# A change to a kernel

A Trainium2 kernel in raw Bass. Each change is traced through the code before it is run; then its result is given, and at the end why.

## The inputs

From the reference program:

~~~python
kernel_name = 'mk_metaformer_d1_conv_nhwc128_r4_08de2f'
~~~

The reference program's inputs, by name, type and shape:

~~~text
x: float32 [16, 56, 56, 32]
L0_conv_w_qkv: float32 [32, 96]
L0_conv_b_qkv: float32 [96]
L0_conv_w_proj: float32 [32, 32]
L0_conv_b_proj: float32 [32]
L0_conv_rel_table: float32 [169, 4]
L0_ffn_router_w: float32 [32, 8]
L0_ffn_router_b: float32 [8]
L0_ffn_expert_w: float32 [8, 32, 32]
L0_ffn_expert_b: float32 [8, 32]
~~~

## The kernel

This version passes the check below. Parts that the changes do not touch are left out, as marked.

~~~python
from contextlib import ExitStack
import numpy as np
import concourse.bass as bass
from concourse import mybir
F32 = mybir.dt.float32
F32R = mybir.dt.float32r
BF16 = mybir.dt.bfloat16
ALU = mybir.AluOpType
ACT = mybir.ActivationFunctionType
AX = mybir.AxisListType.X
IMAGES, SIDE, C = 16, 56, 32
WS, SHIFT, HEADS = 7, 3, 4
D = C // HEADS
SCALE = float(D) ** -0.5
N = WS * WS
E = 8
UNITS = 16
ROWS = 2 * SIDE
A = 4
Q = 16
TOK = A * WS
COLS = Q * N
HALF = COLS // 2
EVEN = N + 1
PAD = 64
SLOT = 32
HN = HEADS * N
GROUPS = 4
LN1_EPS, LN2_EPS = 1e-6, 1e-5
BELOW_ALL = -3.0e38
ROW_CUTS = ((0, 48), (48, 53), (53, 56))
COL_CUTS = ((0, 25), (25, 28))
TRANSFERS = 2 * len(ROW_CUTS) * len(COL_CUTS)
PRE_FILLS = 12
TOKEN_FILLS = 5
WEIGHT_FILLS = 19
AHEAD = 6
MIX_PRODUCTS = (5, 9, 13, 16)
SHIFT_STEP = 2
TOP2_STEPS = 22
PROBS_STEP = 15
GAP_STEP = 9
NORM1 = ("load", "norm1_center", "norm1_square", "norm1_scale")
PRE_ORDER = ("keep", "xt", "xt", "prepare", "qk", "qk", "qk", "qk", "place", "v", "v", "ob", "ob", "obt", "obt")
LATE = ("replicate", "wt", "mix", "mix_drain", "final", "store")
SIDE_TASKS = {
# ... lines 47 to 53 left out
    (8, 2): [("mix", 10), ("top2", 0)], (9, 0): [("mix", 11)], (9, 1): [("top2", 1)],
    (9, 2): [("mix", 12), ("mix_drain", 0)], (10, 0): [("top2", 2), ("mix", 13)], (10, 1): [("top2", 3), ("ob", 0)],
    (10, 2): [("mix", 14), ("top2_exp", 0)], (11, 0): [("mix", 15), ("top2", 4)], (11, 1): [("ob", 1), ("top2", 5)],
    (11, 2): [("mix", 16)], (12, 0): [("mix_drain", 1), ("top2", 6)], (12, 1): [("obt", 0), ("norm1_center", 0)],
    (12, 2): [("final", 0), ("top2", 7)], (13, 0): [("final", 1)], (13, 1): [("norm1_square", 0)],
    (13, 2): [("obt", 1), ("store", 0)], (14, 0): [("norm1_scale", 0)],
}
class Unit:
    def __init__(self, n, slab, par, number=None):
        self.n, self.slab, self.par = n, slab, par
        self.number = number
    def has_before(self, back):
        return self.number is None or self.number >= back
    def has_after(self):
        return self.number is None or self.number < UNITS - 1
    def after(self):
        return Unit(self.n + 1, None, None)
    def before(self, back):
        return Unit(self.n - back, None, None)
def fixed(n):
    return Unit(n, n // 2, n % 2, n)
def in_loop(it, offset):
    return Unit(it * 2 + offset, it + offset // 2, offset % 2)
def macro_step(older, post, att, ahead, next_unit):
    def side(place):
        for name, i in SIDE_TASKS.get(place, ()):
            unit = (next_unit if name in NORM1 else ahead if name in PRE_ORDER else
                    older if name in LATE else post)
            if unit is not None:
                yield name, unit, i
    for s in range(Q):
        yield "scores", att, s
        yield from side((s, 0))
        unit, q = (att, s + AHEAD) if s + AHEAD < Q else (ahead, s + AHEAD - Q)
        if unit is not None:
            yield "maximum", unit, q
            if q % 4 == 3:
                yield "split", unit, q // 4
        if s % 4 == 1:
            unit = att if s > 1 else post
            if unit is not None:
                yield "invert", unit, 2 * ((s // 4 - 1) % GROUPS) + 1
        yield from side((s, 1))
        yield "pv", att, s
        if s % 4 == SHIFT_STEP:
            g = (s // 4 + 1) % GROUPS
            if g or ahead is not None:
                yield "shift", att if g else ahead, g
        if s % 4 == 0:
            unit = att if s else post
            if unit is not None:
                yield "spread_sums", unit, (s // 4 - 1) % GROUPS
                yield "invert", unit, 2 * ((s // 4 - 1) % GROUPS)
        yield from side((s, 2))
        if s % 4 == 3:
            yield "pv_drain", att, s // 4
def program(eng):
    unit = [fixed(n) for n in range(UNITS)] + [None, None]
    for name in NORM1:
        yield name, unit[0], 0
    for k, name in enumerate(PRE_ORDER):
        yield name, unit[0], PRE_ORDER[:k].count(name)
        if name == "keep":
            yield "load", unit[1], 0
    for name in NORM1[1:]:
        yield name, unit[1], 0
    for q in range(AHEAD):
        yield "maximum", unit[0], q
        if q == 3:
            yield "split", unit[0], 0
    yield "shift", unit[0], 0
    yield from macro_step(None, None, *unit[0:3])
    yield from macro_step(None, *unit[0:4])
    yield from macro_step(*unit[0:5])
    yield from macro_step(*unit[1:6])
    with eng.Fori(0, (UNITS - 6) // 2) as it:
        near = [in_loop(it, 2 + k) for k in range(6)]
        yield from macro_step(*near[0:5])
        yield from macro_step(*near[1:6])
    yield from macro_step(*unit[UNITS - 4:UNITS + 1])
    yield from macro_step(*unit[UNITS - 3:UNITS + 2])
    tasks = [task for place in sorted(SIDE_TASKS) for task in SIDE_TASKS[place]]
    yield "spread_sums", unit[UNITS - 1], GROUPS - 1
    yield "invert", unit[UNITS - 1], 2 * GROUPS - 2
    yield "invert", unit[UNITS - 1], 2 * GROUPS - 1
    for name, i in tasks:
        if name not in NORM1 + PRE_ORDER:
            yield name, unit[UNITS - 2] if name in LATE else unit[UNITS - 1], i
    for name, i in tasks:
        if name in LATE:
            yield name, unit[UNITS - 1], i
def shape_constants():
    jj, ii = np.arange(N) // WS, np.arange(N) % WS
    late = lambda t: (t >= WS - SHIFT).astype(int)
    mask = np.zeros((128, 4, PAD), np.float32)
    for kind in range(4):
        for g in range(2):
            region = late(ii) * (kind & 1) + 2 * late(jj) * ((kind >> 1) & g)
            mask[PAD * g:PAD * g + N, kind, :N] = np.where(region[:, None] != region[None, :], -100.0, 0.0)
    shift_sel = np.zeros((128, 4, 2, 2, PAD), np.float32)
    for part in range(2):
        for q in range(4):
            for a in range(A):
                shift_sel[16 * part + 4 * q + a, q, a // 2, a % 2, :N] = 1.0
    weight_sel = np.zeros((96, 2, A, 4, C), np.float32)
    for part in range(3):
        for a in range(A):
            for e in range(E):
                weight_sel[32 * part + 8 * a + e, e // 4, a, e % 4, :] = 1.0
    first3 = np.zeros((128, 128), np.float32)
    first3[:3] = 1.0
    rank = np.tile(np.arange(E, 0, -1, dtype=np.float32), (128, 1))
    return {
        "ident": np.eye(128, dtype=np.float32), "mask": mask, "rank": rank,
        "identb": np.eye(128, dtype=np.float32), "first3": first3, "shift_sel": shift_sel,
        "weight_sel": weight_sel,
    }
CONST_COLS = {"ident": 128, "mask": 4 * PAD, "rank": E}
CONST_BF16_COLS = {"identb": 128, "first3": 128, "shift_sel": 4 * 2 * 128, "weight_sel": E * 128}
WEIGHT_COLS = {"wq": 128, "wk": 128, "biases": 4, "wv": 4 * C, "w_proj_o": 2 * C, "w_proj_b": 4 * 128,
               "wr": A * E, "rb": E, "bv_raw": C, "eb_raw": 128, "we": 2 * C}
def side_by_side(parts, cols):
    whole = np.zeros((128, sum(cols.values())), np.float32)
    c0 = 0
    for name, n in cols.items():
        flat = parts[name].reshape(parts[name].shape[0], n)
        whole[:flat.shape[0], c0:c0 + n] = flat
        c0 += n
    return whole
def laid_out_weights(w_qkv, b_qkv, w_proj, b_proj, router_w, router_b, expert_w, expert_b):
    zeros = lambda *shape: np.zeros(shape, np.float32)
    wq, wk = zeros(A, C, A, C), zeros(A, C, A, C)
# ... lines 186 to 212 left out
def metaformer_block(nc, x, weights, rel_table, consts, consts_bf16, out):
    with ExitStack() as ctx:
        def sb(name, shape, dt=F32):
            return ctx.enter_context(nc.sbuf_tensor(name, shape, dt))
        def bank(name):
            return ctx.enter_context(nc.psum_tensor(name, [128, 512], F32))
# ... lines 219 to 227 left out
        ident, identb, first3 = part["ident"], part["identb"], part["first3"]
# ... lines 229 to 232 left out
        wq, wk = part["wq"], part["wk"]
# ... lines 234 to 248 left out
        bv = sb("bv", [128, Q, C], BF16)
# ... lines 250 to 255 left out
        xt = sb("xt", [128, Q, WS, WS])
# ... lines 257 to 261 left out
        obt = [sb(f"obt{i}", [128, 2, 8, N]) for i in range(2)]
# ... lines 263 to 282 left out
        ps_max, ps_scores, ps_pv = bank("ps_max"), bank("ps_scores"), bank("ps_pv")
        ps_pre, ps_acc = bank("ps_pre"), bank("ps_acc")
        ps_token, ps_weight = bank("ps_token"), [bank(f"ps_weight{i}") for i in range(2)]
        per_unit = {
            "x_loaded": 16 * TRANSFERS, "x_kept_ready": 16, "out_stored": 16 * TRANSFERS,
            "sum1": 1, "mean1": 1, "centered1": 1, "squared1": 1, "sqsum1": 1, "var1": 1,
            "rstd1": 1, "normed1": 1,
            "sum2": 1, "mean2": 1, "centered2": 1, "squared2": 1, "sqsum2": 1, "var2": 1,
            "rstd2": 1, "normed2": 1,
# ... lines 292 to 302 left out
        def sem(name):
            return ctx.enter_context(nc.semaphore(name))
        x_loaded = sem("x_loaded")
# ... lines 306 to 323 left out
        pre_filled = sem("pre_filled")
        pre_drained = sem("pre_drained")
# ... lines 326 to 328 left out
        max_taken = sem("max_taken")
# ... lines 330 to 361 left out
        def upto(name, unit, i=None):
            k = per_unit[name]
            return unit.n * k + (k if i is None else i + 1)
        def over(s, n):
            return s.unsqueeze(2).to_broadcast([s.shape[0], s.shape[1], n])
        def pieces(dram, tile, unit):
            view = tile.rearrange("p j k c -> p (j k) c")
            for b in range(2):
                for r0, r1 in ROW_CUTS:
                    for c0, c1 in COL_CUTS:
                        h = (r0 + SHIFT) % SIDE
                        w = (TOK * unit.par + c0 + SHIFT) % SIDE
                        yield (view[SIDE * b + r0:SIDE * b + r1, c0:c1, :],
                               dram[unit.slab * 2 + b, h:h + r1 - r0, w:w + c1 - c0, :])
        def rel_loads():
            line = (2 * WS - 1) * HEADS
            for g in range(2):
                for mj in range(WS):
                    row = PAD * g + mj * WS
                    yield (rel_raw[row:row + WS, :, :, :].rearrange("p i j h -> p i (j h)"),
                           bass.AP(rel_table.tensor, rel_table.offset + mj * HEADS, [[line, WS], [line, WS], [1, WS * HEADS]]))
        rel_list = list(rel_loads())
        block = ctx.enter_context(nc.Block())
        @block.sync
        def _(sp):
            def load(v, _):
                if v.has_before(1):
                    sp.wait_ge(centered1, upto("centered1", v.before(1)))
                    sp.wait_ge(x_kept_ready, upto("x_kept_ready", v.before(1)))
                for tile, dram in pieces(x, xin, v):
                    sp.dma_start(tile, dram).then_inc(x_loaded, 16)
            def keep(v, _):
                sp.wait_ge(x_loaded, upto("x_loaded", v))
                if v.has_before(2):
                    sp.wait_ge(token_drained, upto("token_drained", v.before(2), 1))
                sp.dma_start(x_kept[v.par].rearrange("p j k c -> p (j k c)"),
                             xin.rearrange("p j k c -> p (j k c)")).then_inc(x_kept_ready, 16)
            def place(v, _):
                sp.wait_ge(pre_drained, upto("pre_drained", v, 5))
                if v.has_before(2):
                    sp.wait_ge(scores_filled, upto("scores_filled", v.before(2)))
                if v.number == 0:
                    sp.wait_ge(zeroed, 1)
                    sp.wait_ge(zeroed_even, 1)
                if v.number == 1:
                    sp.wait_ge(zeroed_odd, 1)
                for h in range(HEADS):
                    for a in range(A):
                        r = slice(C * a + D * h, C * a + D * h + D)
                        sp.dma_start(qbd[v.par][r, :, h, :], qp[r, :, :]).then_inc(q_placed, 16)
                for a in range(A):
                    r = slice(C * a, C * a + C)
                    sp.dma_start(kz[v.par][r, :, a, :], kp[r, :, :]).then_inc(k_placed, 16)
            def replicate(w, _):
                sp.wait_ge(token_drained, upto("token_drained", w, 3))
                if w.has_before(1):
                    sp.wait_ge(mixed, upto("mixed", w.before(1)))
                for a in range(A):
                    for e in range(4):
                        sp.dma_start(x4[C * e:C * e + C, a, :], x2t[C * a:C * a + C, :]).then_inc(x4_ready, 16)
            def store(w, _):
                sp.wait_ge(weight_drained, upto("weight_drained", w))
                for tile, dram in pieces(out, x2[w.par], w):
                    sp.dma_start(dram, tile).then_inc(out_stored, 16)
            for step, unit, i in program(sp):
                if step == "load":
                    load(unit, i)
                elif step == "keep":
                    keep(unit, i)
                elif step == "place":
                    place(unit, i)
                elif step == "replicate":
                    replicate(unit, i)
                elif step == "store":
                    store(unit, i)
            sp.wait_ge(out_stored, UNITS * per_unit["out_stored"])
        @block.gpsimd
        def _(pool):
            def norm1_center(v, _):
                pool.wait_ge(mean1, upto("mean1", v))
                if v.has_before(1):
                    pool.wait_ge(pre_filled, upto("pre_filled", v.before(1), 1))
                nc.gpsimd.tensor_tensor(
                    xc1[:, :, :, :], xin.rearrange("p j k c -> p k j c"),
                    st1[:, 1, :].rearrange("p (j k) -> p k j", j=A).unsqueeze(3).to_broadcast([ROWS, WS, A, C]),
                    ALU.add).then_inc(centered1, 1)
            def norm1_scale(v, _):
                pool.wait_ge(var1, upto("var1", v))
                nc.gpsimd.tensor_tensor(st1[:, 4, :], st1[:, 3, :], minus_half[:, :], ALU.pow).then_inc(rstd1, 1)
                pool.wait_ge(rstd1, upto("rstd1", v))
                pool.wait_ge(squared1, upto("squared1", v))
                xc = xc1[:, :, :, :].rearrange("p k j c -> p (k j) c")
                nc.gpsimd.tensor_tensor(xc, xc, over(st1[:, 4, :], C), ALU.mult).then_inc(normed1, 1)
            def norm2_center(w, _):
                pool.wait_ge(mean2, upto("mean2", w))
                if w.has_before(1):
                    pool.wait_ge(token_filled, upto("token_filled", w.before(1), 3))
                nc.gpsimd.tensor_tensor(
                    xc2[:, :, :, :], x2[w.par].rearrange("p j k c -> p k j c"),
                    st2[:, 1, :].rearrange("p (j k) -> p k j", j=A).unsqueeze(3).to_broadcast([ROWS, WS, A, C]),
                    ALU.add).then_inc(centered2, 1)
            def norm2_scale(w, _):
                pool.wait_ge(var2, upto("var2", w))
                nc.gpsimd.tensor_tensor(st2[:, 4, :], st2[:, 3, :], minus_half[:, :], ALU.pow).then_inc(rstd2, 1)
                pool.wait_ge(rstd2, upto("rstd2", w))
                pool.wait_ge(squared2, upto("squared2", w))
                xc = xc2[:, :, :, :].rearrange("p k j c -> p (k j) c")
                nc.gpsimd.tensor_tensor(xc, xc, over(st2[:, 4, :], C), ALU.mult).then_inc(normed2, 1)
            def invert(u, i):
                g, half = divmod(i, 2)
                quads = slice(2 * half, 2 * half + 2)
                pool.wait_ge(sums_inverted, upto("sums_inverted", u, i))
                pool.wait_ge(pv_drained, upto("pv_drained", u, g))
                if i == 0:
                    if u.has_before(1):
                        pool.wait_ge(projected, upto("projected", u.before(1), 1))
                nc.gpsimd.tensor_tensor(
                    on[:, :, 4 * g + 2 * half:4 * g + 2 * half + 2, :], oe[g % 2][:, quads, :, :].rearrange("p q s n -> p s q n"),
                    rz[g % 2][:, quads, :, :].rearrange("p q s n -> p s q n"), ALU.mult).then_inc(o_normed, 1)
            at = [0]
            def link(ins, w):
                ins.then_inc(top2_step, 1)
                pool.wait_ge(top2_step, upto("top2_step", w, at[0]))
                at[0] += 1
# ... lines 486 to 527 left out
        def _(act):
            def norm1_square(v, _):
                if v.has_before(3):
                    act.wait_ge(sqsum2, upto("sqsum2", v.before(3)))
                else:
                    if v.has_before(1):
                        act.wait_ge(sqsum1, upto("sqsum1", v.before(1)))
                act.wait_ge(centered1, upto("centered1", v))
                nc.scalar.activation(sq[:, :, :, :], xc1[:, :, :, :], ACT.Square).then_inc(squared1, 1)
            def norm2_square(w, _):
                if w.number is None or w.number + 2 < UNITS:
                    act.wait_ge(sqsum1, upto("sqsum1", Unit(w.n + 2, None, None)))
                else:
                    act.wait_ge(sqsum2, upto("sqsum2", w.before(1)))
                act.wait_ge(centered2, upto("centered2", w))
                nc.scalar.activation(sq[:, :, :, :], xc2[:, :, :, :], ACT.Square).then_inc(squared2, 1)
            def xt_drain(v, i):
                act.wait_ge(pre_filled, upto("pre_filled", v, i))
                k0, k1 = (0, 4) if i == 0 else (4, 7)
                if i == 0:
                    if v.has_before(1):
                        act.wait_ge(pre_filled, upto("pre_filled", v.before(1), 7))
                nc.scalar.copy(xt[:, :, k0:k1, :].rearrange("p q k i -> p k q i"),
                                    ps_pre[:, 0:(k1 - k0) * ROWS].rearrange("p (k q i) -> p k q i", q=Q, i=WS)).then_inc(pre_drained, 1)
            def qk_drain(v, i):
                act.wait_ge(pre_filled, upto("pre_filled", v, 2 + i))
                src = ps_pre[:, 0:HALF].rearrange("p (q n) -> p q n", n=N)
                if i < 2:
                    if v.has_before(1):
                        act.wait_ge(q_placed, upto("q_placed", v.before(1)))
                    ins = nc.scalar.activation(qp[:, 8 * i:8 * i + 8, :], src, ACT.Identity,
                                               bias=biases[:, 3:4], scale=SCALE)
                else:
                    if v.has_before(1):
                        act.wait_ge(k_placed, upto("k_placed", v.before(1)))
                    ins = nc.scalar.activation(kp[:, 8 * (i - 2):8 * (i - 2) + 8, 0:N], src, ACT.Identity,
                                               bias=biases[:, 1:2])
                ins.then_inc(pre_drained, 1)
            def v_drain(v, i):
                act.wait_ge(pre_filled, upto("pre_filled", v, 6 + i))
                if v.has_before(2):
                    act.wait_ge(pv_done, upto("pv_done", v.before(2)))
                if v.number == 1:
                    act.wait_ge(odd_v_zeroed, 2)
                for g in range(2):
                    r = slice(PAD * g, PAD * g + N)
                    ins = nc.scalar.copy(
                        vb[v.par][r, 8 * i:8 * i + 8, :, :, D * g:D * g + D].rearrange("p q s h d -> p (q s h) d"),
                        ps_pre[r, :].rearrange("p (t d) -> p t d", d=D))
                ins.then_inc(pre_drained, 1)
            def ob_drain(v, i):
                act.wait_ge(pre_filled, upto("pre_filled", v, 8 + i))
                if i == 0:
                    if v.has_before(1):
                        act.wait_ge(pre_filled, upto("pre_filled", v.before(1)))
                for p in range(2):
                    ins = nc.scalar.copy(obs[:, :, :, i, p, :].rearrange("p i b s -> p b i s"),
                                         ps_pre[:, 256 * p:256 * p + 256].rearrange("p (b i s) -> p b i s", b=2, s=16))
                ins.then_inc(pre_drained, 1)
            def obt_drain(v, i):
                act.wait_ge(pre_filled, upto("pre_filled", v, 10 + i))
                if i == 0:
                    if v.has_before(2):
                        act.wait_ge(projected, upto("projected", v.before(2), 1))
                nc.scalar.copy(
                    obt[v.par][:, :, 4 * i:4 * i + 4, :].rearrange("p s i n -> p i s n"),
                    ps_pre[:, :].rearrange("p (i s n) -> p i s n", s=2, n=PAD)[:, :, :, 0:N]).then_inc(pre_drained, 1)
            def shift_drain(u, g):
                act.wait_ge(shift_turned, upto("shift_turned", u, g))
                if g >= 2:
                    act.wait_ge(scores_filled, upto("scores_filled", u, 4 * (g - 2) + 3))
                else:
                    if u.has_before(1):
                        act.wait_ge(scores_filled, upto("scores_filled", u.before(1), 4 * (g + 2) + 3))
                if u.number == 0 and g == 1:
                    act.wait_ge(zeroed_odd, 1)
                nc.scalar.copy(mr[g % 2][0:32, :], ps_scores[0:32, 0:HN // 2].bitcast(BF16)).then_inc(shift_rows_ready, 1)
            def exponentials(u, q):
                act.wait_ge(scores_filled, upto("scores_filled", u, q))
                if q >= 2:
                    act.wait_ge(pv_done, upto("pv_done", u, q - 2))
                else:
                    if u.has_before(1):
                        act.wait_ge(pv_done, upto("pv_done", u.before(1), q + Q - 2))
                nc.scalar.activation(pt[q % 2][:, :, :, :].rearrange("p s h n -> p (s h n)"),
                                          ps_scores[:, 0:2 * HN], ACT.Exp).then_inc(probs_ready, 1)
            def pv_drain(u, g):
                act.wait_ge(pv_done, upto("pv_done", u, 4 * g + 3))
                if g >= 2:
                    act.wait_ge(o_normed, upto("o_normed", u, 2 * (g - 2) + 1))
                else:
                    if u.has_before(1):
                        act.wait_ge(o_normed, upto("o_normed", u.before(1), 2 * (g + 2) + 1))
                nc.scalar.copy(oe[g % 2][:, :, :, :].rearrange("p q s n -> p (q s n)"), ps_pv[:, 0:HALF]).then_inc(pv_drained, 1)
            def y_drain(w, b):
                act.wait_ge(projected, upto("projected", w, b))
                if b == 0:
                    if w.has_before(2):
                        act.wait_ge(weight_filled, upto("weight_filled", w.before(2)))
                    elif w.has_before(1):
                        act.wait_ge(token_filled, upto("token_filled", w.before(1), 1))
                nc.scalar.activation(
                    ym[:, :, SIDE * b:SIDE * b + SIDE].rearrange("p k (i j) -> p i k j", j=WS),
                    ps_acc[:, 0:HALF].rearrange("p (i k j) -> p i k j", k=WS, j=WS), ACT.Identity,
                    bias=biases[:, 2:3]).then_inc(y_drained, 1)
            def x2t_drain(w, i):
                act.wait_ge(token_filled, upto("token_filled", w, 2 + i))
                if i == 0:
                    if w.has_before(1):
                        act.wait_ge(x4_ready, upto("x4_ready", w.before(1)))
                c0, c1 = (0, 4 * ROWS) if i == 0 else (4 * ROWS, COLS)
                nc.scalar.copy(x2t[:, c0:c1], ps_token[:, 0:c1 - c0]).then_inc(token_drained, 1)
            def top2_exp(w, _):
                act.wait_ge(top2_step, upto("top2_step", w, GAP_STEP))
                nc.scalar.activation(top[:, 3, :], top[:, 2, :], ACT.Exp).then_inc(gap_exp, 1)
            def wt_drain(w, _):
                act.wait_ge(weight_filled, upto("weight_filled", w, 0))
                nc.scalar.copy(wt[:, :], ps_weight[0][0:96, 0:COLS // 2].bitcast(BF16)).then_inc(weight_drained, 1)
            def mix_drain(w, half):
                act.wait_ge(mixed, upto("mixed", w, 2 * half + 1))
                if half == 0:
                    if w.has_after():
                        act.wait_ge(token_filled, upto("token_filled", w.after(), 1))
                    else:
                        act.wait_ge(weight_filled, upto("weight_filled", w.before(1)))
                nc.scalar.copy(ym[:, :, :].rearrange("p k r -> p (k r)")[:, HALF * half:HALF * half + HALF],
                                    ps_acc[:, 0:HALF]).then_inc(sum_drained, 1)
            act.dma_start(const_tile[:, :], consts).then_inc(consts_loaded, 16)
            act.dma_start(weight_tile[:, :], weights).then_inc(weights_loaded, 16)
            act.dma_start(const_bf16_tile[:, :], consts_bf16).then_inc(weights_loaded, 16)
            act.wait_ge(rel_zeroed, 1)
            for dst, src in rel_list:
                act.dma_start(dst, src).then_inc(rel_loaded, 16)
            for step, unit, i in program(act):
                if step == "norm1_square":
                    norm1_square(unit, i)
                elif step == "norm2_square":
                    norm2_square(unit, i)
                elif step == "prepare" and unit.number == 0:
                    act.wait_ge(weights_ready, 1)
                elif step == "xt":
# ... lines 669 to 694 left out
        def _(dve):
            def norm1_center(v, _):
                dve.wait_ge(x_loaded, upto("x_loaded", v))
                if v.has_before(1):
                    dve.wait_ge(centered1, upto("centered1", v.before(1)))
                nc.vector.tensor_reduce(st1[:, 0, :], xin.rearrange("p j k c -> p (j k) c"), AX, ALU.add).then_inc(sum1, 1)
                dve.wait_ge(sum1, upto("sum1", v))
                nc.vector.tensor_scalar(st1[:, 1, :], st1[:, 0, :], -1.0 / C, None, ALU.mult).then_inc(mean1, 1)
            def norm1_scale(v, _):
                dve.wait_ge(squared1, upto("squared1", v))
                if v.has_before(1):
                    dve.wait_ge(normed1, upto("normed1", v.before(1)))
                nc.vector.tensor_reduce(st1[:, 2, :], sq[:, :, :, :].rearrange("p k j c -> p (k j) c"), AX, ALU.add).then_inc(sqsum1, 1)
                dve.wait_ge(sqsum1, upto("sqsum1", v))
                nc.vector.tensor_scalar(st1[:, 3, :], st1[:, 2, :], 1.0 / C, LN1_EPS, ALU.mult, ALU.add).then_inc(var1, 1)
            def norm2_center(w, _):
                dve.wait_ge(token_drained, upto("token_drained", w, 1))
                if w.has_before(1):
                    dve.wait_ge(centered2, upto("centered2", w.before(1)))
                nc.vector.tensor_reduce(st2[:, 0, :], x2[w.par].rearrange("p j k c -> p (j k) c"), AX, ALU.add).then_inc(sum2, 1)
                dve.wait_ge(sum2, upto("sum2", w))
                nc.vector.tensor_scalar(st2[:, 1, :], st2[:, 0, :], -1.0 / C, None, ALU.mult).then_inc(mean2, 1)
            def norm2_scale(w, _):
                dve.wait_ge(squared2, upto("squared2", w))
                if w.has_before(1):
                    dve.wait_ge(normed2, upto("normed2", w.before(1)))
                nc.vector.tensor_reduce(st2[:, 2, :], sq[:, :, :, :].rearrange("p k j c -> p (k j) c"), AX, ALU.add).then_inc(sqsum2, 1)
                dve.wait_ge(sqsum2, upto("sqsum2", w))
                nc.vector.tensor_scalar(st2[:, 3, :], st2[:, 2, :], 1.0 / C, LN2_EPS, ALU.mult, ALU.add).then_inc(var2, 1)
            def maximum(u, q):
                dve.wait_ge(max_filled, upto("max_filled", u, q))
                nc.vector.tensor_reduce(
                    mx[(q // 4) % 2][:, :, q % 4, :],
                    ps_max[0:2 * N, 0:2 * A * EVEN].rearrange("p (s a m) -> p s a m", s=2, a=A)[:, :, :, 0:N], AX, ALU.max).then_inc(max_taken, 1)
            def split(u, g):
                m = mx[g % 2].rearrange("p s q a -> p s (q a)")
                hi, lo = ms[g % 2][:, :, 0, :], ms[g % 2][:, :, 1, :]
                dve.wait_ge(max_taken, upto("max_taken", u, 4 * g + 3))
                if g >= 2:
                    dve.wait_ge(shift_turned, upto("shift_turned", u, g - 2))
                else:
                    if u.has_before(1):
                        dve.wait_ge(shift_turned, upto("shift_turned", u.before(1), g + 2))
                nc.vector.tensor_scalar(hi, m, -1.0, None, ALU.mult).then_inc(shift_rounded, 1)
                dve.wait_ge(shift_rounded, upto("shift_rounded", u, g))
                nc.vector.scalar_tensor_tensor(out=lo, in0=m, scalar=-1.0, in1=hi, op0=ALU.mult,
                                                    op1=ALU.subtract).then_inc(shift_split, 1)
            def spread_sums(u, g):
                dve.wait_ge(pv_drained, upto("pv_drained", u, g))
                if g >= 2:
                    dve.wait_ge(o_normed, upto("o_normed", u, 2 * (g - 2) + 1))
                else:
                    if u.has_before(1):
                        dve.wait_ge(o_normed, upto("o_normed", u.before(1), 2 * (g + 2) + 1))
                nc.vector.memset(waited[:, :], 0.0)
                nc.vector.stream_shuffle(rz[g % 2][:, :, :, :].rearrange("p q s n -> p (q s n)"),
                                         oe[g % 2][:, :, :, :].rearrange("p q s n -> p (q s n)"),
                                         [16 + k % 16 for k in range(SLOT)]).then_inc(sums_spread, 1)
            def invert(u, i):
                g, half = divmod(i, 2)
                dve.wait_ge(sums_spread, upto("sums_spread", u, g))
                sums = rz[g % 2][:, 2 * half:2 * half + 2, :, :].rearrange("p q s n -> p (q s n)")
                nc.vector.reciprocal(sums, sums).then_inc(sums_inverted, 1)
            def residual(w, i):
                dve.wait_ge(token_filled, upto("token_filled", w, i))
                dve.wait_ge(x_kept_ready, upto("x_kept_ready", w))
                k0, k1 = (0, 4) if i == 0 else (4, 7)
                if i == 0:
                    if w.has_before(2):
                        dve.wait_ge(out_stored, upto("out_stored", w.before(2)))
                nc.vector.tensor_tensor(
                    x2[w.par][:, :, k0:k1, :].rearrange("p j k c -> p k j c"),
                    ps_token[0:ROWS, 0:(k1 - k0) * 128].rearrange("p (k j c) -> p k j c", j=A, c=C),
                    x_kept[w.par][:, :, k0:k1, :].rearrange("p j k c -> p k j c"), ALU.add).then_inc(token_drained, 1)
            def router(w, _):
                dve.wait_ge(token_filled, upto("token_filled", w, 4))
                nc.vector.tensor_tensor(
                    logits[:, :, :], ps_token[0:ROWS, 0:TOK * E].rearrange("p (t e) -> p t e", e=E),
                    rb[:, :].unsqueeze(1).to_broadcast([ROWS, TOK, E]), ALU.add).then_inc(token_drained, 1)
            at = [0]
            def link(ins, w):
                ins.then_inc(top2_step, 1)
                dve.wait_ge(top2_step, upto("top2_step", w, at[0]))
                at[0] += 1
            def at_largest(w, vals, m):
                link(nc.vector.tensor_reduce(top[:, m, :], vals, AX, ALU.max), w)
                link(nc.vector.tensor_tensor(tmp[:, :, :], vals, over(top[:, m, :], E), ALU.is_equal), w)
                link(nc.vector.tensor_tensor(tmp[:, :, :], tmp[:, :, :],
                                             rank[:, :].unsqueeze(1).to_broadcast([ROWS, TOK, E]), ALU.mult), w)
            def first_of_them(w, r, pick):
                link(nc.vector.tensor_reduce(top[:, r, :], tmp[:, :, :], AX, ALU.max), w)
                link(nc.vector.tensor_tensor(pick, tmp[:, :, :], over(top[:, r, :], E), ALU.is_equal), w)
# ... lines 787 to 827 left out
            def final(w, i):
                dve.wait_ge(weight_filled, upto("weight_filled", w, 17 + i))
                k0, k1 = (0, 4) if i == 0 else (4, 7)
                tokens = x2[w.par][:, :, k0:k1, :].rearrange("p j k c -> p k j c")
                nc.vector.tensor_tensor(
                    tokens, ps_weight[(17 + i) % 2][0:ROWS, 0:(k1 - k0) * 128].rearrange("p (k j c) -> p k j c", j=A, c=C),
                    tokens, ALU.add).then_inc(weight_drained, 1)
            V = nc.vector
            def ones(buf):
                for g in range(2):
                    ins = V.memset(buf[PAD * g:PAD * g + N, :, :, :, 16 + D * g:16 + D * g + D].rearrange(
                        "p q s h t -> p (q s h) t"), 1.0)
                return ins
            count = [0]
            def chain(ins):
                ins.then_inc(weight_step, 1)
                count[0] += 1
                dve.wait_ge(weight_step, count[0])
            def prepare():
                dve.wait_ge(weights_loaded, 32)
                dve.wait_ge(consts_loaded, 16)
# ... lines 849 to 879 left out
            for step, unit, i in program(dve):
# ... lines 881 to 910 left out
                elif step == "final":
                    final(unit, i)
        @block.tensor
        def _(pe):
            mm = nc.tensor.matmul
            def xt_turn(v, i):
                if i or v.has_before(1):
                    pe.wait_ge(pre_drained, upto("pre_drained", v, i - 1))
                pe.wait_ge(normed1, upto("normed1", v))
                for k in range(*((0, 4) if i == 0 else (4, 7))):
                    ins = nc.tensor.transpose(ps_pre[:, (k % 4) * ROWS:(k % 4) * ROWS + ROWS],
                                              xc1[:, k, :, :].rearrange("p j c -> p (j c)"), ident[0:ROWS, 0:ROWS])
                ins.then_inc(pre_filled, 1)
            def qk(v, i):
                pe.wait_ge(pre_drained, upto("pre_drained", v, 1 + i))
                b = i % 2
                mm(ps_pre[:, 0:HALF], (wq if i < 2 else wk)[:, :],
                        xt[:, 8 * b:8 * b + 8, :, :].rearrange("p q k i -> p (q k i)"), start=True, stop=True).then_inc(pre_filled, 1)
            def v_products(v, i):
                pe.wait_ge(pre_drained, upto("pre_drained", v, 5 + i))
                mm(ps_pre[:, :], first3[:, :], bv[:, :, :].rearrange("p q c -> p (q c)"), start=True, stop=False,
                   skip_group_check=True)
                for q in range(8):
                    keys = xt[:, 8 * i + q, :, :].rearrange("p k i -> p (k i)")
                    for g in range(2):
                        ins = mm(ps_pre[PAD * g:PAD * g + N, 64 * q:64 * q + 64], keys,
                                 wv[:, g, :, :].rearrange("p s c -> p (s c)"), start=False,
                                 stop=(q == 7), skip_group_check=True)
                ins.then_inc(pre_filled, 1)
            def ob(v, i):
                pe.wait_ge(pre_drained, upto("pre_drained", v, 7 + i))
                for hh in range(2):
                    h = 2 * hh + i
                    for p in range(2):
                        for last_row in range(2):
                            kind = last_row + 2 * (v.par and p)
                            w0, w1 = (WS, WS + 1) if last_row else (0, WS)
                            dst = ps_pre[PAD * hh:PAD * hh + PAD, 256 * p:256 * p + 256].rearrange(
                                "p (b i s) -> p b i s", b=2, s=16)[:, :, w0:w1, :]
                            src = vb[v.par][:, :, p, h, 0:16].rearrange("p (b i) s -> p b i s", b=2)[:, :, w0:w1, :]
                            ins = mm(dst, bt[:, h, kind, :], src, start=True, stop=True)
                ins.then_inc(pre_filled, 1)
            def ob_turn(v, i):
                pe.wait_ge(pre_drained, upto("pre_drained", v, 9 + i))
                for k in range(4):
                    ins = nc.tensor.transpose(ps_pre[:, 128 * k:128 * k + 128],
                                              obs[:, 4 * i + k, :, :, :, :].rearrange("p b h s t -> p (b h s t)"),
                                              ident[:, :])
                ins.then_inc(pre_filled, 1)
            def max_scores(u, q):
                if q or u.has_before(1):
                    pe.wait_ge(max_taken, upto("max_taken", u, q - 1))
                if q == 0:
                    pe.wait_ge(q_placed, upto("q_placed", u))
                    pe.wait_ge(k_placed, upto("k_placed", u))
                for s in range(2):
                    ins = mm(ps_max[0:2 * N, A * EVEN * s:A * EVEN * s + A * EVEN],
                             qbd[u.par][:, q, 2 * s:2 * s + 2, :].rearrange("p h n -> p (h n)").bitcast(F32R),
                             kz[u.par][:, q, :, 0:EVEN].bitcast(F32R), start=True, stop=True)
                ins.then_inc(max_filled, 1)
            def shift_turn(u, g):
                pe.wait_ge(shift_split, upto("shift_split", u, g))
                for s in range(2):
                    ins = nc.tensor.transpose(
                        ps_scores[0:32, :].bitcast(BF16)[:, 2 * N * s:2 * N * s + 2 * N],
                        ms[g % 2][:, s, :, :].rearrange("p k r -> p (k r)"), identb[0:2 * N, 0:2 * N])
                ins.then_inc(shift_turned, 1)
# ... lines 978 to 1004 left out
            def y(w, b):
# ... lines 1006 to 1021 left out
                ins.then_inc(projected, 1)
            def turn_back(bank, i):
                for k in range(*((0, 4) if i == 0 else (4, 7))):
                    ins = nc.tensor.transpose(bank[0:ROWS, (k % 4) * 128:(k % 4) * 128 + 128], ym[:, k, :],
                                              ident[:, :])
                return ins
            def back(w, i):
                pe.wait_ge(y_drained, upto("y_drained", w))
                if i or w.has_before(1):
                    pe.wait_ge(token_drained, upto("token_drained", w, i - 1))
                turn_back(ps_token, i).then_inc(token_filled, 1)
            def x2t_turn(w, i):
                pe.wait_ge(token_drained, upto("token_drained", w, 1 + i))
                pe.wait_ge(normed2, upto("normed2", w))
                for k in range(*((0, 4) if i == 0 else (4, 7))):
                    ins = nc.tensor.transpose(ps_token[:, (k % 4) * ROWS:(k % 4) * ROWS + ROWS],
                                              xc2[:, k, :, :].rearrange("p j c -> p (j c)"), ident[0:ROWS, 0:ROWS])
                ins.then_inc(token_filled, 1)
            def router(w, _):
                pe.wait_ge(token_drained, upto("token_drained", w, 3))
                for k in range(WS):
                    ins = mm(ps_token[0:ROWS, 32 * k:32 * k + 32], x2t[:, ROWS * k:ROWS * k + ROWS],
                             wr[:, :, :].rearrange("p a e -> p (a e)"), start=True, stop=True)
                ins.then_inc(token_filled, 1)
            def wt_turn(w, _):
                if w.has_before(1):
                    pe.wait_ge(weight_drained, upto("weight_drained", w.before(1)))
                pe.wait_ge(top2_step, upto("top2_step", w))
                for k in range(WS):
                    ins = nc.tensor.transpose(ps_weight[0][0:96, :].bitcast(BF16)[:, ROWS * k:ROWS * k + ROWS],
                                              w_parts[:, k, :, :].rearrange("p t e -> p (t e)"),
                                              identb[0:ROWS, 0:ROWS])
                ins.then_inc(weight_filled, 1)
            def mix(w, i):
                if i < 16:
# ... lines 1057 to 1061 left out
                    mm(ps_weight[(1 + i) % 2][:, 0:HALF], weight_sel[:, eh, a, :], wt[:, HALF * half:HALF * half + HALF],
                            start=True, stop=True).then_inc(weight_filled, 1)
                if i not in MIX_PRODUCTS:
                    return
# ... lines 1066 to 1082 left out
            def final(w, i):
                pe.wait_ge(sum_drained, upto("sum_drained", w))
                pe.wait_ge(weight_drained, upto("weight_drained", w, 15 + i))
                turn_back(ps_weight[(17 + i) % 2], i).then_inc(weight_filled, 1)
# ... lines 1087 to 1122 left out
def kernel(x, L0_conv_w_qkv, L0_conv_b_qkv, L0_conv_w_proj, L0_conv_b_proj, L0_conv_rel_table,
# ... lines 1124 to 1138 left out
    args = [nc.dram_tensor(name, a.shape, mybir.dt.from_np(a.dtype), kind="ExternalInput").ap()
            for name, a in arrays.items()]
    args.append(nc.dram_tensor("out", (IMAGES, SIDE, SIDE, C), F32, kind="ExternalOutput").ap())
# ... lines 1142 to 1144 left out
~~~

## The check

Each version is built for the chip and then run in the instruction-level simulator with its race detector on. The run must end, and the outputs must be finite and agree with the reference within bounds. A version can fail by a data race, a semaphore race, a deadlock, NaN or inf, wrong values, a read of memory that it has not written, or a refusal by the build. The simulator fills memory that was never written with NaN and refuses most reads of bytes that still belong to an earlier tile. The race detector takes semaphore waits and drains, with what follows from them, as order. Queue order serves between TensorE's matmuls and transposes, except in the row-tile case below; on another engine it does not order a compute instruction's write after an earlier compute instruction's read, whatever the distance. It also counts as data races, when nothing orders them, two engines on one PSUM bank and 32-partition quadrant, reads included; two matmuls from different row tiles of one tiling mode into one bank and quadrant; and two Pool instructions in which different Q7 cores both read or both write the same 16 partitions, the cores being counted from each operand's start partition. A wait on an engine's compute instruction covers its earlier compute instructions. Most reads of SBUF or PSUM bytes last written under another tensor's name are refused, padding included.

## Change 1, to the kernel above

~~~diff
--- before.py
+++ after.py
@@ -58,6 +58,11 @@
     (12, 2): [("final", 0), ("top2", 7)], (13, 0): [("final", 1)], (13, 1): [("norm1_square", 0)],
     (13, 2): [("obt", 1), ("store", 0)], (14, 0): [("norm1_scale", 0)],
 }
+PROLOGUE = tuple((0, name) for name in NORM1 + ("keep",)) + ((1, "load"),) + tuple(
+    (0, name) for name in ("xt", "xt", "prepare", "qk", "qk", "qk", "qk", "place", "v", "v")) + (
+    (1, "norm1_center"), (0, "ob"), (0, "ob"), (1, "norm1_square"), (0, "obt"), (0, "obt"), (1, "norm1_scale")) + tuple(
+    (0, "maximum") for _ in range(AHEAD))
+TAIL = ((0, 6), (1, 2), (0, 2), (1, 2), (0, 3), (1, 1), (0, 3), (1, 1), (0, 3), (1, 1), (0, 7), (1, 12), (2, 24))
 class Unit:
     def __init__(self, n, slab, par, number=None):
         self.n, self.slab, self.par = n, slab, par
@@ -109,17 +114,12 @@
             yield "pv_drain", att, s // 4
 def program(eng):
     unit = [fixed(n) for n in range(UNITS)] + [None, None]
-    for name in NORM1:
-        yield name, unit[0], 0
-    for k, name in enumerate(PRE_ORDER):
-        yield name, unit[0], PRE_ORDER[:k].count(name)
-        if name == "keep":
-            yield "load", unit[1], 0
-    for name in NORM1[1:]:
-        yield name, unit[1], 0
-    for q in range(AHEAD):
-        yield "maximum", unit[0], q
-        if q == 3:
+    seen = []
+    for n, name in PROLOGUE:
+        k = seen.count((n, name))
+        seen.append((n, name))
+        yield name, unit[n], k
+        if name == "maximum" and k == 3:
             yield "split", unit[0], 0
     yield "shift", unit[0], 0
     yield from macro_step(None, None, *unit[0:3])
@@ -136,12 +136,14 @@
     yield "spread_sums", unit[UNITS - 1], GROUPS - 1
     yield "invert", unit[UNITS - 1], 2 * GROUPS - 2
     yield "invert", unit[UNITS - 1], 2 * GROUPS - 1
-    for name, i in tasks:
-        if name not in NORM1 + PRE_ORDER:
-            yield name, unit[UNITS - 2] if name in LATE else unit[UNITS - 1], i
-    for name, i in tasks:
-        if name in LATE:
-            yield name, unit[UNITS - 1], i
+    late = [task for task in tasks if task[0] in LATE]
+    rest = [task for task in tasks if task[0] not in NORM1 + PRE_ORDER + LATE]
+    chains = [[(name, unit[UNITS - 2], i) for name, i in late], [(name, unit[UNITS - 1], i) for name, i in rest],
+              [(name, unit[UNITS - 1], i) for name, i in late]]
+    for chain, count in TAIL:
+        for _ in range(count):
+            yield chains[chain].pop(0)
+    assert not any(chains)
 def shape_constants():
     jj, ii = np.arange(N) // WS, np.arange(N) % WS
     late = lambda t: (t >= WS - SHIFT).astype(int)
@@ -381,6 +383,13 @@
                     yield (rel_raw[row:row + WS, :, :, :].rearrange("p i j h -> p i (j h)"),
                            bass.AP(rel_table.tensor, rel_table.offset + mj * HEADS, [[line, WS], [line, WS], [1, WS * HEADS]]))
         rel_list = list(rel_loads())
+        def pre_bank(v, fill):
+            return ps_token if v.number == 0 and fill % 2 else ps_pre
+        def pre_free(v, fill):
+            operands = (-1, -1, 1, 1, 1, 1, 1, 1, 7, 7, 9, 9)[fill]
+            return max(operands, fill - 2) if v.number == 0 else fill - 1
+        def max_bank(u, q):
+            return ps_token if u.number == 0 and q < AHEAD and q % 2 else ps_max
         block = ctx.enter_context(nc.Block())
         @block.sync
         def _(sp):
@@ -548,10 +557,10 @@
                     if v.has_before(1):
                         act.wait_ge(pre_filled, upto("pre_filled", v.before(1), 7))
                 nc.scalar.copy(xt[:, :, k0:k1, :].rearrange("p q k i -> p k q i"),
-                                    ps_pre[:, 0:(k1 - k0) * ROWS].rearrange("p (k q i) -> p k q i", q=Q, i=WS)).then_inc(pre_drained, 1)
+                                    pre_bank(v, i)[:, 0:(k1 - k0) * ROWS].rearrange("p (k q i) -> p k q i", q=Q, i=WS)).then_inc(pre_drained, 1)
             def qk_drain(v, i):
                 act.wait_ge(pre_filled, upto("pre_filled", v, 2 + i))
-                src = ps_pre[:, 0:HALF].rearrange("p (q n) -> p q n", n=N)
+                src = pre_bank(v, 2 + i)[:, 0:HALF].rearrange("p (q n) -> p q n", n=N)
                 if i < 2:
                     if v.has_before(1):
                         act.wait_ge(q_placed, upto("q_placed", v.before(1)))
@@ -573,7 +582,7 @@
                     r = slice(PAD * g, PAD * g + N)
                     ins = nc.scalar.copy(
                         vb[v.par][r, 8 * i:8 * i + 8, :, :, D * g:D * g + D].rearrange("p q s h d -> p (q s h) d"),
-                        ps_pre[r, :].rearrange("p (t d) -> p t d", d=D))
+                        pre_bank(v, 6 + i)[r, :].rearrange("p (t d) -> p t d", d=D))
                 ins.then_inc(pre_drained, 1)
             def ob_drain(v, i):
                 act.wait_ge(pre_filled, upto("pre_filled", v, 8 + i))
@@ -582,7 +591,7 @@
                         act.wait_ge(pre_filled, upto("pre_filled", v.before(1)))
                 for p in range(2):
                     ins = nc.scalar.copy(obs[:, :, :, i, p, :].rearrange("p i b s -> p b i s"),
-                                         ps_pre[:, 256 * p:256 * p + 256].rearrange("p (b i s) -> p b i s", b=2, s=16))
+                                         pre_bank(v, 8 + i)[:, 256 * p:256 * p + 256].rearrange("p (b i s) -> p b i s", b=2, s=16))
                 ins.then_inc(pre_drained, 1)
             def obt_drain(v, i):
                 act.wait_ge(pre_filled, upto("pre_filled", v, 10 + i))
@@ -591,7 +600,7 @@
                         act.wait_ge(projected, upto("projected", v.before(2), 1))
                 nc.scalar.copy(
                     obt[v.par][:, :, 4 * i:4 * i + 4, :].rearrange("p s i n -> p i s n"),
-                    ps_pre[:, :].rearrange("p (i s n) -> p i s n", s=2, n=PAD)[:, :, :, 0:N]).then_inc(pre_drained, 1)
+                    pre_bank(v, 10 + i)[:, :].rearrange("p (i s n) -> p i s n", s=2, n=PAD)[:, :, :, 0:N]).then_inc(pre_drained, 1)
             def shift_drain(u, g):
                 act.wait_ge(shift_turned, upto("shift_turned", u, g))
                 if g >= 2:
@@ -656,6 +665,7 @@
             act.dma_start(weight_tile[:, :], weights).then_inc(weights_loaded, 16)
             act.dma_start(const_bf16_tile[:, :], consts_bf16).then_inc(weights_loaded, 16)
             act.wait_ge(rel_zeroed, 1)
+            act.wait_ge(x_loaded, per_unit["x_loaded"])
             for dst, src in rel_list:
                 act.dma_start(dst, src).then_inc(rel_loaded, 16)
             for step, unit, i in program(act):
@@ -725,7 +735,7 @@
                 dve.wait_ge(max_filled, upto("max_filled", u, q))
                 nc.vector.tensor_reduce(
                     mx[(q // 4) % 2][:, :, q % 4, :],
-                    ps_max[0:2 * N, 0:2 * A * EVEN].rearrange("p (s a m) -> p s a m", s=2, a=A)[:, :, :, 0:N], AX, ALU.max).then_inc(max_taken, 1)
+                    max_bank(u, q)[0:2 * N, 0:2 * A * EVEN].rearrange("p (s a m) -> p s a m", s=2, a=A)[:, :, :, 0:N], AX, ALU.max).then_inc(max_taken, 1)
             def split(u, g):
                 m = mx[g % 2].rearrange("p s q a -> p s (q a)")
                 hi, lo = ms[g % 2][:, :, 0, :], ms[g % 2][:, :, 1, :]
@@ -914,57 +924,63 @@
         def _(pe):
             mm = nc.tensor.matmul
             def xt_turn(v, i):
-                if i or v.has_before(1):
+                if v.has_before(1):
                     pe.wait_ge(pre_drained, upto("pre_drained", v, i - 1))
                 pe.wait_ge(normed1, upto("normed1", v))
                 for k in range(*((0, 4) if i == 0 else (4, 7))):
-                    ins = nc.tensor.transpose(ps_pre[:, (k % 4) * ROWS:(k % 4) * ROWS + ROWS],
+                    ins = nc.tensor.transpose(pre_bank(v, i)[:, (k % 4) * ROWS:(k % 4) * ROWS + ROWS],
                                               xc1[:, k, :, :].rearrange("p j c -> p (j c)"), ident[0:ROWS, 0:ROWS])
                 ins.then_inc(pre_filled, 1)
             def qk(v, i):
-                pe.wait_ge(pre_drained, upto("pre_drained", v, 1 + i))
+                pe.wait_ge(pre_drained, upto("pre_drained", v, pre_free(v, 2 + i)))
                 b = i % 2
-                mm(ps_pre[:, 0:HALF], (wq if i < 2 else wk)[:, :],
+                mm(pre_bank(v, 2 + i)[:, 0:HALF], (wq if i < 2 else wk)[:, :],
                         xt[:, 8 * b:8 * b + 8, :, :].rearrange("p q k i -> p (q k i)"), start=True, stop=True).then_inc(pre_filled, 1)
             def v_products(v, i):
-                pe.wait_ge(pre_drained, upto("pre_drained", v, 5 + i))
-                mm(ps_pre[:, :], first3[:, :], bv[:, :, :].rearrange("p q c -> p (q c)"), start=True, stop=False,
+                pe.wait_ge(pre_drained, upto("pre_drained", v, pre_free(v, 6 + i)))
+                bank = pre_bank(v, 6 + i)
+                mm(bank[:, :], first3[:, :], bv[:, :, :].rearrange("p q c -> p (q c)"), start=True, stop=False,
                    skip_group_check=True)
                 for q in range(8):
                     keys = xt[:, 8 * i + q, :, :].rearrange("p k i -> p (k i)")
                     for g in range(2):
-                        ins = mm(ps_pre[PAD * g:PAD * g + N, 64 * q:64 * q + 64], keys,
+                        ins = mm(bank[PAD * g:PAD * g + N, 64 * q:64 * q + 64], keys,
                                  wv[:, g, :, :].rearrange("p s c -> p (s c)"), start=False,
                                  stop=(q == 7), skip_group_check=True)
                 ins.then_inc(pre_filled, 1)
             def ob(v, i):
-                pe.wait_ge(pre_drained, upto("pre_drained", v, 7 + i))
+                pe.wait_ge(pre_drained, upto("pre_drained", v, pre_free(v, 8 + i)))
                 for hh in range(2):
                     h = 2 * hh + i
                     for p in range(2):
                         for last_row in range(2):
                             kind = last_row + 2 * (v.par and p)
                             w0, w1 = (WS, WS + 1) if last_row else (0, WS)
-                            dst = ps_pre[PAD * hh:PAD * hh + PAD, 256 * p:256 * p + 256].rearrange(
+                            dst = pre_bank(v, 8 + i)[PAD * hh:PAD * hh + PAD, 256 * p:256 * p + 256].rearrange(
                                 "p (b i s) -> p b i s", b=2, s=16)[:, :, w0:w1, :]
                             src = vb[v.par][:, :, p, h, 0:16].rearrange("p (b i) s -> p b i s", b=2)[:, :, w0:w1, :]
                             ins = mm(dst, bt[:, h, kind, :], src, start=True, stop=True)
                 ins.then_inc(pre_filled, 1)
             def ob_turn(v, i):
-                pe.wait_ge(pre_drained, upto("pre_drained", v, 9 + i))
+                pe.wait_ge(pre_drained, upto("pre_drained", v, pre_free(v, 10 + i)))
                 for k in range(4):
-                    ins = nc.tensor.transpose(ps_pre[:, 128 * k:128 * k + 128],
+                    ins = nc.tensor.transpose(pre_bank(v, 10 + i)[:, 128 * k:128 * k + 128],
                                               obs[:, 4 * i + k, :, :, :, :].rearrange("p b h s t -> p (b h s t)"),
                                               ident[:, :])
                 ins.then_inc(pre_filled, 1)
             def max_scores(u, q):
-                if q or u.has_before(1):
+                if u.number == 0 and q < AHEAD:
+                    if q >= 2:
+                        pe.wait_ge(max_taken, upto("max_taken", u, q - 2))
+                    elif q == 1:
+                        pe.wait_ge(pre_drained, upto("pre_drained", u))
+                else:
                     pe.wait_ge(max_taken, upto("max_taken", u, q - 1))
                 if q == 0:
                     pe.wait_ge(q_placed, upto("q_placed", u))
                     pe.wait_ge(k_placed, upto("k_placed", u))
                 for s in range(2):
-                    ins = mm(ps_max[0:2 * N, A * EVEN * s:A * EVEN * s + A * EVEN],
+                    ins = mm(max_bank(u, q)[0:2 * N, A * EVEN * s:A * EVEN * s + A * EVEN],
                              qbd[u.par][:, q, 2 * s:2 * s + 2, :].rearrange("p h n -> p (h n)").bitcast(F32R),
                              kz[u.par][:, q, :, 0:EVEN].bitcast(F32R), start=True, stop=True)
                 ins.then_inc(max_filled, 1)
~~~

### Trace

1. Hunks in diff order.
 - `PROLOGUE` and `TAIL` tables are added.
 - `program` runs the prologue from the table. Unit 1's `norm1_center`, `norm1_square` and `norm1_scale` move between unit 0's `v`, `ob` and `obt`.
 - The tail is cut into three chains: late of 14, rest of 15, late of 15.
 - `pre_bank`, `pre_free` and `max_bank` put unit 0's odd fills, and its odd maxima below 6, into `ps_token`.
 - The five kinds of ACT drain read `pre_bank`.
 - ACT waits for `x_loaded` 192 before the rel loads.
 - The DVE `maximum` reads `max_bank`.
 - PE fills write `pre_bank`, with waits from `pre_free`. `xt_turn` loses its wait between the fills of unit 0. `max_scores` gets new waits.

2. Prologue order. Does it yield the same steps? Unit 0 gives load, three norms, keep, two xt, prepare, four qk, place, two v, two ob, two obt and six maxima. Unit 1 gives load and three norms. `seen.count` gives qk 0..3 and maximum 0..5, and `split` follows k = 3. The set is complete.

3. Could the earlier unit 1 norms block?
 - DVE `norm1_center(1)` waits for `x_loaded` 384. SP's `load(1)` needs `centered1` 1 and `x_kept_ready` 16, both from steps placed earlier.
 - Pool waits for `mean1` 2 and `pre_filled` 2. The latter needs `normed1` 1, earlier on Pool.
 - ACT's `norm1_square(1)` waits for `sqsum1` 1 and `centered1` 2, then continues to `obt_drain`.
 - PE's obt waits for `pre_drained` 10, which the two ob drains give before ACT reaches the square.
 No cycle appears.

4. Data of those moved norms. Pool overwrites `xc1` after `pre_filled` 2, so both transpose groups have finished reading it. `sq` is rewritten after `sqsum1` 1. `st1` column 1 is rewritten after DVE waits for `centered1` 1. `xin` is reloaded only after `x_kept_ready`. Each reuse has its wait.

5. ACT's added wait: could different increments meet 192? Unit 0 sends 12 DMAs of 16, exactly 192. Unit 1's DMAs follow SP's `keep`, which waits for the full 192, and then `x_kept_ready`. The first 192 can come only from unit 0. SP's load(0) waits for nothing, so ACT cannot block it.

6. Fills of unit 0 by hand, with the `pre_drained` value waited for.
 - Fill 0 goes to ps_pre and fill 1 to ps_token, with no drain wait and no earlier printed use.
 - Fills 2 and 3: max(1, 0) and max(1, 1) give value 2. Both halves of `xt` are written and both banks are free.
 - Fill 4 waits for 3, so fill 2 is drained. Fill 5 waits for 4, so fill 3 is drained.
 - Fill 6 waits for 5 and fill 7 for 6.
 - Fills 8 and 9 wait for 8, so both `vb` halves are drained as well as fills 6 and 7.
 - Fills 10 and 11 wait for 10, so `obs` is complete and fills 8 and 9 are drained.
 Every fill finds fill − 2 drained, and its operands ready.

7. Does ACT read the bank being filled? `xt_drain`, `qk_drain`, `v_drain`, `ob_drain` and `obt_drain` pass i, 2+i, 6+i, 8+i and 10+i, the same indices as PE. While ACT reads fill f, PE may write at most f+1, in the other bank. PE's matmuls complete in program order, so `pre_filled` value f+1 means fill f is complete.

8. `v_products` fill 7 in ps_token: the first matmul has `start=True` over 128 partitions and 512 columns, clearing the bits of the whole bank, and the rest accumulate in the same `bank`. By the Trainium skill's PSUM page, one such first matmul per bank and quadrant is the sound form. Width is 512 fp32, one bank.

9. Other units. `number` is None in the loop and not 0 elsewhere, so the bank is ps_pre and `pre_free` gives fill − 1: 1+i, 5+i, 7+i and 9+i as before. In `xt_turn`, `v.has_before(1)` is true for all of these, so the wait stays for both i.

10. Maxima of unit 0.
 - q = 0 uses ps_max with the placement waits.
 - q = 1 uses ps_token after `pre_drained` 12, so ACT's read of fill 11 is over.
 - q = 2 waits for `max_taken` 1, which frees ps_max. q = 3 waits for 2, which frees ps_token. q = 4 waits for 3 and q = 5 for 4.
 - q = 6 uses ps_max and waits for 6, so q = 4 is certainly read.
 - q = 15 waits for 15, and unit 1 q = 0 waits for 16.
 DVE selects by the same test. It reads columns 0..399 on 98 partitions, all written by the two matmuls of 200 columns.

11. Who next writes ps_token? `back(0, 0)` waits for `y_drained` and, for w = 0, for no `token_drained`. DVE's read for q = 5 could be open. PE, however, ran `max_scores(0, 6)` first, with `max_taken` ≥ 6, in the first macro step, while `back` of unit 0 comes in a later one. The q = 5 read is closed by that wait.

12. Tail counts. Late: replicate, wt, 17 mix, two mix_drain, two final, store = 24. TAIL chain 0: 6+2+3+3+3+7 = 24, and chain 2 has 24. Rest: two y, two back, three norm2, two x2t, one router, eight top2, one top2_exp = 19. TAIL chain 1: 2+2+1+1+1+12 = 19. The early entries of `SIDE_TASKS` are left out, but the sums agree with the printed fill counts.

13. Tail order, taking replicate and wt ahead of the mixes.
 - Six late steps reach mix 3, then y 0 and y 1.
 - Mix 4 and 5 follow, then back 0 and 1, mixes 6..8 and norm2_center.
 - Next come mixes 9..11, norm2_square, mix 12, mix_drain 0, mix 13 and norm2_scale.
 - The end of chain 0 is mixes 14..16, mix_drain 1, final, store.
 Is ps_acc shared wrongly? The first product is at mix 5, after both y. Its own waits are left out.
 `mix_drain(14, 0)` waits for `token_filled(15, 1)`, and back 1 is placed before it, so no deadlock and no overwrite of `ym`.

14. Remaining tail resources. `y_drain(15)` waits for `weight_filled(13)`, already issued. `residual(15)` waits for `out_stored(13)`. `norm2_square(15)` waits for `sqsum2(14)`. Pool's `norm2_center(15)` waits for `token_filled(14, 3)`. `final(14)` waits for `sum_drained(14)`, whose two drains precede it. `replicate(15)` waits for `mixed(14)`. All producers stand earlier in the new order.

15. PE's and DVE's `prepare`, any bank they use, and the waits inside y, mix and top2 are partly left out; nothing printed puts one in ps_token.

16. Forecast: no printed access is left open. The riskiest is unit 0's borrowing of ps_token up to q = 5, closed toward `back(0, 0)` by `max_scores(0, 6)` waiting for `max_taken` 6, and on entry by `pre_drained` 12. The remaining doubt is the omitted code. A pass is expected.

Verdict before the run: it passes the check (chance of passing: 87 in 100).

### Result

The version passed the check.

## Why change 1 passed

A near version failed with a data race:

~~~text
PsumBankConflict: PSUM bank conflict (core 0): PE WRITE(ps_token) and the earlier Activation READ(ps_token) both use PSUM bank 5, partitions 0-31, and nothing orders them: the earlier instruction is Activation instruction #35 and engine PE is only synchronized with Activation instructions through #32.
Prior Instruction I-1563 : ACT TensorCopy wait:S[pre_filled]>=12 out=[dt.float32@obt0_set+196:[[784, 128], [49, 4], [392, 2], [1, 49]]] in=[dt.float32@ps_token_set:[[512, 128], [64, 8], [1, 49]]]  update:S[pre_drained]++1
[cut]
~~~

From that version to this one:

~~~diff
--- before.py
+++ after.py
@@ -63,5 +63,5 @@
     (1, "norm1_center"), (0, "ob"), (0, "ob"), (1, "norm1_square"), (0, "obt"), (0, "obt"), (1, "norm1_scale")) + tuple(
     (0, "maximum") for _ in range(AHEAD))
-TAIL = ((0, 8), (1, 2), (0, 2), (1, 2), (0, 3), (1, 1), (0, 3), (1, 1), (0, 3), (1, 1), (0, 5), (1, 12), (2, 24))
+TAIL = ((0, 6), (1, 2), (0, 2), (1, 2), (0, 3), (1, 1), (0, 3), (1, 1), (0, 3), (1, 1), (0, 7), (1, 12), (2, 24))
 class Unit:
     def __init__(self, n, slab, par, number=None):
@@ -973,4 +973,6 @@
                     if q >= 2:
                         pe.wait_ge(max_taken, upto("max_taken", u, q - 2))
+                    elif q == 1:
+                        pe.wait_ge(pre_drained, upto("pre_drained", u))
                 else:
                     pe.wait_ge(max_taken, upto("max_taken", u, q - 1))
~~~

The tightest place is the hand-over of `ps_token` from unit 0's last pre fill to its odd maxima. `pre_bank` sends fill 11 there, and `obt_drain(0, 1)` reads it on ACT. `max_bank` then sends maximum 1 to the same bank. PE's last earlier wait on `pre_drained` is for 10, in `ob_turn`, and covers the drains only through the second ob drain. The line that closes the gap is `pe.wait_ge(pre_drained, upto("pre_drained", u))` under `elif q == 1`, which asks for 12.

The near version lacks that branch. Its message names a PE write of `ps_token` against Activation instruction #35, a copy to `obt0_set+196`. The offset is 4 × 49, so this is the second obt drain. PE was ordered only through #32, likely the ob drain that brings the count to 10, with `norm1_square(1)` and the first obt drain between. The message does not print the PE instruction; it is likely `max_scores(0, 1)`.

The rule, from the check and the message, is that two engines on one bank and quadrant need an order. The skill's PSUM page calls the same overlap a hardware error.

Later odd maxima wait for the maximum two back. `max_scores(0, 6)` waits for `max_taken` 6 before `back(0, 0)` refills the bank.

The near version's `TAIL` also began with eight late steps, likely putting mix 5's product before unit 15's `y`. Its effect was not run separately.

The trace in hindsight. The forecast was right. Step 10 decided it with "q = 1 uses ps_token after `pre_drained` 12", and step 11 closed the bank's exit. Step 6's wait values recount correctly.

Step 1's "late of 14, rest of 15, late of 15" names the units. The chains hold 24, 19 and 24, as step 12 has it and as `TAIL` sums. Step 1 is false on `norm1_scale`: in `PROLOGUE` it still stands after both of unit 0's obt steps, and only unit 1's `norm1_center` and `norm1_square` move ahead of them.

Step 10 is also false in "reads columns 0..399". The slice `0:N` takes 49 of every 50 columns, so 392 columns are read and column 399 is not.

Steps 12 and 13 rested partly on left-out `SIDE_TASKS` entries, and step 15 left `prepare`, y, mix and top2 open. The pass settles these doubts for the check, including the tail's build assert.

To carry over. When a PSUM bank is lent to another series of fills, check at each hand-over that the new writer waits for the old reader's last drain; a wait for an earlier drain count, here 10 instead of 12, leaves that read open.
